# A change to a kernel

A Trainium2 kernel in Tile for eight cores. Each change is traced through the code before it is run; then its result is given, and at the end why.

## The inputs

From the reference program:

~~~python
kernel_name = 'mk_prb_d2_jaxref_r8_00fd4c'
~~~

The reference program's inputs, by name, type and shape, before any split over the cores:

~~~text
L0_attn_query: bfloat16 [2, 512, 256]
L0_attn_w_q: bfloat16 [256, 2048]
L0_attn_b_q: bfloat16 [2048]
L0_attn_w_k: bfloat16 [256, 2048]
L0_attn_b_k: bfloat16 [2048]
L0_attn_w_v: bfloat16 [256, 2048]
L0_attn_b_v: bfloat16 [2048]
L0_attn_w_o: bfloat16 [2048, 256]
L0_attn_b_o: bfloat16 [256]
L0_ffn_sim_matrix: bfloat16 [256, 32]
L0_ffn_gates: bfloat16 [32]
L0_ffn_w_q: bfloat16 [32, 64, 256]
L0_ffn_w_k: bfloat16 [32, 64, 256]
L0_ffn_w_v: bfloat16 [32, 64, 256]
L0_ffn_o_weights: bfloat16 [32, 64, 256]
L1_attn_Wq: bfloat16 [256, 256]
L1_attn_bq: bfloat16 [256]
L1_attn_Wk: bfloat16 [256, 256]
L1_attn_bk: bfloat16 [256]
L1_attn_Wv: bfloat16 [256, 256]
L1_attn_bv: bfloat16 [256]
L1_attn_Wo: bfloat16 [256, 256]
L1_attn_bo: bfloat16 [256]
L1_ffn_gate_weight: bfloat16 [8, 256]
L1_ffn_gate_up_proj: bfloat16 [8, 1024, 256]
L1_ffn_down_proj: bfloat16 [8, 256, 512]
~~~

## The kernel

This version passes the check below.

~~~python
import math
from contextlib import ExitStack, nullcontext
import ml_dtypes
import numpy as np
import concourse.bass as bass
import concourse.tile as tile
from concourse import mybir
from concourse.libnrt import (
    PhysicalAddress,
    get_dma_mask_from_physical,
    logical_to_physical_core_id,
)
BF = mybir.dt.bfloat16
F32 = mybir.dt.float32
U32 = mybir.dt.uint32
POOL = mybir.EngineType.Pool
ALU = mybir.AluOpType
ACTF = mybir.ActivationFunctionType
AX = mybir.AxisListType
NEG = -1e30
C8 = ("core_a", "core_b", "hbm")
C4 = ("core_b", "hbm")
def input_shard_spec():
    return {
        "L0_attn_query": ("core_a", None, None),
        "L0_attn_w_q": (None, C4),
        "L0_attn_b_q": (C4,),
        "L0_attn_w_k": (None, C4),
        "L0_attn_b_k": (C4,),
        "L0_attn_w_v": (None, C4),
        "L0_attn_b_v": (C4,),
        "L0_attn_w_o": (C4, None),
        "L1_ffn_gate_up_proj": (C8, None, None),
        "L1_ffn_down_proj": (C8, None, None),
    }
def _peers(arm):
    base = arm.logical - arm.logical % 8
    res = []
    for r in range(8):
        ph = logical_to_physical_core_id(base + r, arm.node_id_4)
        res.append((PhysicalAddress.from_phys(ph), get_dma_mask_from_physical(arm.pa.phys, ph)))
    return res
def _pick(masks, per):
    taken = 0
    res = [0] * len(masks)
    for k in sorted(range(len(masks)), key=lambda i: bin(masks[i]).count("1")):
        free = [e for e in range(16) if (masks[k] >> e) & 1 and not (taken >> e) & 1][:per]
        assert len(free) == per, (masks, per)
        res[k] = sum(1 << e for e in free)
        taken |= res[k]
    return res
def _consts():
    p = np.arange(128)
    ident = np.eye(128, dtype=np.float32)
    maskd = np.where(p[None, :] > p[:, None], NEG, 0.0).astype(np.float32)
    id2 = (p[:, None] % 64 == np.arange(64)[None, :]).astype(np.float32)
    id32 = (p[:, None] % 32 == np.arange(32)[None, :]).astype(np.float32)
    hm = (p[:, None] // 32 == (np.arange(64) // 16)[None, :]).astype(np.float32)
    blk4 = 0.25 * (p[:, None] // 16 == np.arange(4)[None, :]).astype(np.float32)
    cb = np.concatenate([ident, maskd, id2, id32, hm, blk4], axis=1).astype(ml_dtypes.bfloat16)
    inde = (p[:, None] // 4 == np.arange(32)[None, :]).astype(np.float32)
    tri = (np.arange(32)[None, :] < p[:, None] // 4).astype(np.float32)
    rm = (p[:, None] % 4 == np.arange(4)[None, :]).astype(np.float32)
    iota8 = np.tile(np.arange(8, dtype=np.float32)[None, :], (128, 1))
    par = 0.5 * np.stack([p < 64, p >= 64], axis=1).astype(np.float32)
    id33 = (p[:, None] == np.arange(33)[None, :]).astype(np.float32)
    cf = np.concatenate([inde, tri, rm, iota8, par, id33], axis=1).astype(np.float32)
    c = np.arange(224)
    maske = np.where(c[None, :] - 96 > (p % 32)[:, None], NEG, 0.0).astype(ml_dtypes.bfloat16)
    start = 2 ** (-2 ** (-(math.log2(16) - 3)))
    sl = np.array([start * start**i for i in range(16)], dtype=np.float32)
    parts = []
    rem = sl.astype(np.float64)
    for _ in range(3):
        s = rem.astype(np.float32).astype(ml_dtypes.bfloat16).astype(np.float64)
        parts.append(s)
        rem = rem - s
    qrow = np.zeros((6, 4, 4, 4, 32))
    for k in range(3):
        for g in range(4):
            for h in range(4):
                qrow[k, g, :, h, :] = parts[k][4 * g + h]
                qrow[3 + k, g, :, h, :] = parts[k][4 * g + h]
    krow = np.zeros((6, 2, 4, 2, 4, 32))
    for r in range(4):
        for n in range(4):
            pos = 128 * n + 32 * r + np.arange(32) - 511
            a = -256.0 * ((-pos) // 256)
            krow[0:3, n // 2, :, n % 2, r, :] = a
            krow[3:6, n // 2, :, n % 2, r, :] = pos - a
    qk = np.stack([qrow.reshape(6, 2048), krow.reshape(6, 2048)], axis=1).astype(ml_dtypes.bfloat16)
    return cb, cf, maske, qk
def kernel(tc, ins, outs):
    nc = tc.nc
    PE, ACT, DVE, GP, SP = nc.tensor, nc.scalar, nc.vector, nc.gpsimd, nc.sync
    ET = mybir.EngineType
    I = ins
    x = I["L0_attn_query"]
    out = outs[0]
    cb_np, cf_np, me_np, qk_np = _consts()
    cb_d = nc.inline_tensor(cb_np, name="cbd")
    cf_d = nc.inline_tensor(cf_np, name="cfd")
    me_d = nc.inline_tensor(me_np, name="med")
    qk_d = nc.inline_tensor(qk_np, name="qkd")
    XNS = 2200
    SC0 = 1.0 / math.sqrt(128.0)
    with (
        tc.sbuf_pool(name="sb", bufs=1) as sb,
        tc.sbuf_pool(name="wk", bufs=3) as wk,
        tc.psum_pool(name="psA", bufs=2) as psA,
        tc.psum_pool(name="psB", bufs=2) as psB,
        tc.psum_pool(name="psC", bufs=4) as psC,
        tc.manual_schedule(engines={ET.SP}),
    ):
        def T(shape, dt, name):
            return sb.tile(shape, dt, name=name)
        def two(shape, dt, name):
            return [T(shape, dt, name + "ab"[k]) for k in range(2)]
        recv1 = two([128, 2, 256], BF, "recv1")
        XT = two([128, 2, 2, 8, 32], BF, "XT")
        recvK = two([70, 4, 256], BF, "recvK")
        recvV = two([128, 2, 4, 65], BF, "recvV")
        recv3 = two([128, 4, 256], BF, "recv3")
        recv4 = two([64, 8, 256], BF, "recv4")
        xt = T([128, 4, 256], BF, "xt")
        xr = x[0].rearrange("(n p) c -> p n c", p=128)
        SP.dma_start(out=xt[:, 0:2, :], in_=xr[:, 0:2, :])
        ACT.dma_start(out=xt[:, 2:4, :], in_=xr[:, 2:4, :])
        cb = T([128, 420], BF, "cb")
        ACT.dma_start(out=cb[:], in_=cb_d[:, :])
        cf = T([128, 111], F32, "cf")
        brow = T([8, 128], BF, "brow")
        wsb = {}
        for nm in ("q", "k", "v"):
            wsb[nm] = T([128, 2, 512], BF, "w" + nm)
        SP.dma_start(out=wsb["q"][:], in_=I["L0_attn_w_q"].rearrange("(a p) f -> p a f", p=128))
        ACT.dma_start(out=wsb["k"][:], in_=I["L0_attn_w_k"].rearrange("(a p) f -> p a f", p=128))
        SP.dma_start(out=brow[0:4, :], in_=I["L0_attn_b_q"].rearrange("(h d) -> h d", d=128))
        SP.dma_start(out=brow[4:8, :], in_=I["L0_attn_b_v"].rearrange("(h d) -> h d", d=128))
        SP.dma_start(out=wsb["v"][:], in_=I["L0_attn_w_v"].rearrange("(a p) f -> p a f", p=128))
        simb = T([128, 2, 32], BF, "simb")
        SP.dma_start(out=simb[:], in_=I["L0_ffn_sim_matrix"].rearrange("(a p) e -> p a e", p=128))
        SP.dma_start(out=cf[:], in_=cf_d[:, :])
        gatb = T([128, 32], BF, "gatb")
        SP.dma_start(out=gatb[:], in_=I["L0_ffn_gates"].rearrange("(o e) -> o e", o=1).to_broadcast([128, 32]))
        for k in range(2):
            SP.dma_start(out=recvK[k][64:70].rearrange("p a b -> p (a b)"), in_=qk_d[:, 1, 1024 * k:1024 * k + 1024])
        brow1 = T([8, 64], BF, "brow1")
        for k, nm in enumerate(("bq", "bv")):
            SP.dma_start(out=brow1[4 * k:4 * k + 4, :], in_=I["L1_attn_" + nm].rearrange("(h d) -> h d", d=64))
        gw = T([8, 256], BF, "gw")
        SP.dma_start(out=gw[:], in_=I["L1_ffn_gate_weight"][:, :])
        bo = T([1, 2, 256], BF, "bo")
        SP.dma_start(out=bo[:, 0, :], in_=I["L0_attn_b_o"].rearrange("(o c) -> o c", o=1))
        SP.dma_start(out=bo[:, 1, :], in_=I["L1_attn_bo"].rearrange("(o c) -> o c", o=1))
        guT = T([128, 2, 1024], BF, "guT")
        dpT = T([128, 4, 256], BF, "dpT")
        for a in range(2):
            SP.dma_start_transpose(out=guT[:, a, :], in_=I["L1_ffn_gate_up_proj"][0][:, a * 128:(a + 1) * 128])
        for t in range(4):
            SP.dma_start_transpose(out=dpT[:, t, :], in_=I["L1_ffn_down_proj"][0][:, t * 128:(t + 1) * 128])
        wo = T([128, 4, 256], BF, "wo")
        SP.dma_start(out=wo[:], in_=I["L0_attn_w_o"].rearrange("(h p) f -> p h f", p=128))
        fv = T([128, 16, 256], BF, "fv")
        SP.dma_start(out=fv[:], in_=I["L0_ffn_w_v"].rearrange("e (s h) c -> (e s) h c", s=4))
        fo = T([128, 16, 256], BF, "fo")
        SP.dma_start(out=fo[:], in_=I["L0_ffn_o_weights"].rearrange("e (s h) c -> (e s) h c", s=4))
        jsp = SP.partition_id() % 4
        xo = two([64, 256], BF, "xo")
        xv = x[0].rearrange("(n j i) c -> n j i c", n=4, j=4)
        for n in range(4):
            SP.dma_start(out=xo[n // 2][32 * (n % 2):32 * (n % 2) + 32, :], in_=xv[n, bass.ds(jsp, 1)].rearrange("o i c -> (o i) c"))
        w1q = T([128, 2, 320], BF, "w1q")
        w1k = T([128, 2, 256], BF, "w1k")
        w1v = T([128, 2, 256], BF, "w1v")
        wo1 = T([64, 4, 256], BF, "wo1")
        for t, nm in ((w1k, "Wk"), (w1v, "Wv"), (w1q, "Wq")):
            SP.dma_start(out=t[:, :, 0:256], in_=I["L1_attn_" + nm].rearrange("(a p) f -> p a f", p=128))
        SP.dma_start(out=wo1[:], in_=I["L1_attn_Wo"].rearrange("(g p) f -> p g f", p=64))
        Qz = two([70, 4, 256], BF, "Qz")
        qkv = qk_d[:, 0, :].rearrange("p (g n c) -> p g n c", g=4, n=4)
        for k in range(2):
            SP.dma_start(out=Qz[k][64:70].rearrange("p g (n c) -> p g n c", n=2), in_=qkv[:, :, 2 * k:2 * k + 2, :])
        mask1 = T([128, 128], BF, "mask1")
        SP.dma_start(out=mask1[:], in_=me_d[:, bass.ds(96 - 32 * jsp, 128)])
        jdv = DVE.partition_id() % 4
        ident = cb[:, 0:128]
        maskd = cb[:, 128:256]
        id2 = cb[:, 256:320]
        id32 = cb[:, 320:352]
        hmk = cb[:, 352:416]
        blk4 = cb[0:64, 416:420]
        inde = cf[:, 0:32]
        tri = cf[:, 32:64]
        rm = cf[:, 64:68]
        iota8 = cf[:, 68:76]
        par = cf[:, 76:78]
        id33 = cf[0:33, 78:111]
        GP.memset(recv4[0][:], 0)
        warm = T([1, 1], F32, "warm")
        DVE.memset(warm[:], 0.0)
        ACT.activation(out=warm[:], in_=warm[:], func=ACTF.Exp)
        mh = T([128, 2], F32, "mh")
        GP.memset(mh[:], -0.5)
        mo = T([128, 1], F32, "mo")
        GP.memset(mo[:], -1.0)
        onesb = T([128, 128], BF, "onesb")
        DVE.memset(onesb[:], 1.0)
        onesf = T([128, 128], F32, "onesf")
        DVE.memset(onesf[:], 1.0)
        GP.memset(w1q[:, :, 256:320], 0)
        mv0 = T([128, 4, 2], F32, "mv0")
        rs0 = T([128, 4], F32, "rs0")
        xnb = T([128, 4, 256], BF, "xnb")
        xnT = T([128, 2, 512], BF, "xnT")
        def ln0_stats(hf):
            for t in (2 * hf, 2 * hf + 1):
                st = wk.tile([128, 6], F32, name="bnst")
                DVE.bn_stats(out=st[:], in_=xt[:, t, :])
                DVE.bn_aggr(out=mv0[:, t, :], in_=st[:])
            ve = T([128, 2], F32, "ve0%d" % hf)
            DVE.tensor_scalar(out=ve[:], in0=mv0[:, 2 * hf:2 * hf + 2, 1], scalar1=1e-5, scalar2=None, op0=ALU.add)
            GP.tensor_tensor(out=rs0[:, 2 * hf:2 * hf + 2], in0=ve[:], in1=mh[:], op=ALU.pow)
        def ln0_norm(hf):
            for t in (2 * hf, 2 * hf + 1):
                DVE.tensor_scalar(out=xnb[:, t, :], in0=xt[:, t, :], scalar1=mv0[:, t, 0:1], scalar2=rs0[:, t:t + 1], op0=ALU.subtract, op1=ALU.mult)
        def ln0_T(hf):
            pt = psB.tile([128, 2, 256], BF, name="tpb", tag="b")
            for a in range(2):
                for t in range(2):
                    PE.transpose(pt[:, a, t * 128:(t + 1) * 128], xnb[:, 2 * hf + t, a * 128:(a + 1) * 128], ident)
            DVE.tensor_copy(out=xnT[:, :, 256 * hf:256 * hf + 256], in_=pt[:])
        bT = T([128, 8], F32, "bT")
        bqs = T([128, 4], F32, "bqs")
        def bias0():
            pb = psC.tile([128, 8], BF, name="pbias", tag="c")
            PE.transpose(pb[:], brow[:], ident[0:8, 0:8])
            DVE.tensor_copy(out=bT[:], in_=pb[:])
            DVE.tensor_scalar(out=bqs[:], in0=bT[:, 0:4], scalar1=SC0, scalar2=None, op0=ALU.mult)
        qT = T([128, 4, 512], BF, "qT")
        kT = T([128, 4, 512], BF, "kT")
        vv = T([128, 4, 4, 129], BF, "vv")
        GP.memset(vv[:, :, :, 128:129], 1.0)
        def qk_proj(h, hf):
            c0 = 256 * hf
            pq = psC.tile([128, 512], F32, name="pq", tag="c")
            for k, nm in enumerate("qk"):
                for a in range(2):
                    PE.matmul(pq[:, 256 * k:256 * k + 256], lhsT=wsb[nm][:, a, h * 128:(h + 1) * 128], rhs=xnT[:, a, c0:c0 + 256], start=a == 0, stop=a == 1)
            yield
            ACT.activation(out=qT[:, h, c0:c0 + 256], in_=pq[:, 0:256], func=ACTF.Identity, bias=bqs[:, h:h + 1], scale=SC0)
            (DVE.tensor_copy if h % 2 else ACT.copy)(out=kT[:, h, c0:c0 + 256], in_=pq[:, 256:512])
            yield
        def v_proj(t):
            pv = psC.tile([128, 512], F32, name="pv", tag="c")
            for a in range(2):
                PE.matmul(pv[:], lhsT=xnT[:, a, t * 128:(t + 1) * 128], rhs=wsb["v"][:, a, :], start=a == 0, stop=a == 1)
            yield
            dst, src = vv[:, t, :, 0:128], pv[:].rearrange("p (h d) -> p h d", h=4)
            ACT.copy(out=dst, in_=src)
            yield
        OT = two([128, 4, 256], BF, "OT")
        class Unit:
            def mx(self):
                self.nm = wk.tile([128, 1], F32, name="nm", bufs=6)
                DVE.tensor_reduce(out=self.nm[:], in_=self.S[:, 0:self.N], axis=AX.X, op=ALU.max, negate=True)
            def e(self):
                N = self.N
                self.P = wk.tile([128, 512], BF, name="P", bufs=5)
                ACT.activation(out=self.P[:, 0:N], in_=self.S[:, 0:N], func=ACTF.Exp, bias=self.nm[:])
            def t1(self):
                N, pp, eng = self.N, self.pp, self.ev
                self.PT = wk.tile([128, 512], BF, name="PT", bufs=4)
                if eng:
                    ACT.copy(out=self.PT[:, 0:N], in_=pp[:, 0:N])
                else:
                    DVE.tensor_copy(out=self.PT[:, 0:N], in_=pp[:, 0:N])
        pos = {}
        sref = {}
        class U0(Unit):
            ev = 0
            def __init__(self, h, n):
                self.h, self.n, self.N = h, n, 128 * (n + 1)
            def s(self):
                h, n, N = self.h, self.n, self.N
                self.S = psA.tile([128, 512], F32, name="S", tag="a")
                sref[h, n] = PE.matmul(self.S[:, 0:N], lhsT=qT[:, h, n * 128:(n + 1) * 128], rhs=kT[:, h, 0:N], start=True, stop=True)
                PE.matmul(self.S[:, N - 128:N], lhsT=ident, rhs=maskd, start=False, stop=True, skip_group_check=True)
            def t0(self):
                pp = psB.tile([128, 512], BF, name="pp", tag="b")
                for kb in range(self.n + 1):
                    PE.transpose(pp[:, kb * 128:(kb + 1) * 128], self.P[:, kb * 128:(kb + 1) * 128], ident)
                self.pp = pp
            def p(self):
                h, n = self.h, self.n
                n2 = n % 2
                if n2 == 0:
                    pos[0] = psC.tile([128, 2, 129], F32, name="po", tag="c")
                po = pos[0]
                for kb in range(n + 1):
                    PE.matmul(po[:, n2, :], lhsT=self.PT[:, kb * 128:(kb + 1) * 128], rhs=vv[:, kb, h, :], start=kb == 0, stop=kb == n)
                if n2:
                    rr = wk.tile([128, 2], F32, name="rr")
                    DVE.reciprocal(out=rr[:], in_=po[:, :, 128])
                    self.O = wk.tile([128, 2, 128], BF, name="On", bufs=3)
                    if n == 1:
                        DVE.tensor_tensor(out=self.O[:], in0=po[:, :, 0:128], in1=rr[:].unsqueeze(2).to_broadcast([128, 2, 128]), op=ALU.mult)
                    else:
                        for k in range(2):
                            ACT.activation(out=self.O[:, k, :], in_=po[:, k, 0:128], func=ACTF.Copy, scale=rr[:, k:k + 1])
            def q(self):
                h, n = self.h, self.n
                if n % 2:
                    pt = psB.tile([128, 2, 128], BF, name="pot", tag="b")
                    for k in range(2):
                        PE.transpose(pt[:, k, :], self.O[:, k, :], ident)
                    dst = OT[n // 2][:, h, :].rearrange("p (j n i) -> p n j i", n=2, j=4)
                    src = pt[:].rearrange("p n (j i) -> p n j i", j=4)
                    if h % 2:
                        ACT.activation(out=dst, in_=src, func=ACTF.Identity, bias=bT[:, 4 + h:5 + h])
                    else:
                        DVE.tensor_scalar(out=dst, in0=src, scalar1=bT[:, 4 + h:5 + h], scalar2=None, op0=ALU.add)
        wvd = T([128, 2, 64], BF, "wvd")
        wodT = T([128, 2, 64], BF, "wodT")
        wod = T([64, 256], BF, "wod")
        cT = T([64, 128], BF, "cT")
        pool_op = [None]
        def gating():
            yield
            rsp = T([128, 4, 2], BF, "rsp")
            GP.tensor_copy(out=rsp[:, :, 0], in_=rs0[:])
            GP.tensor_tensor(out=rsp[:, :, 1], in0=rs0[:], in1=rsp[:, :, 0], op=ALU.subtract)
            mr = T([128, 4], F32, "mr")
            GP.tensor_tensor(out=mr[:], in0=rs0[:], in1=mv0[:, :, 0], op=ALU.mult)
            mrp = T([128, 4, 2], BF, "mrp")
            GP.tensor_copy(out=mrp[:, :, 0], in_=mr[:])
            GP.tensor_tensor(out=mrp[:, :, 1], in0=mr[:], in1=mrp[:, :, 0], op=ALU.subtract)
            sm = T([128, 2, 33], F32, "sm")
            simf = T([128, 2, 32], F32, "simf")
            GP.tensor_copy(out=simf[:], in_=simb[:])
            GP.tensor_tensor(out=sm[:, :, 0:32], in0=simb[:], in1=simb[:], op=ALU.mult)
            yield
            ps = psC.tile([128, 3, 2], F32, name="psr", tag="c")
            for a in range(2):
                for t in range(4):
                    PE.matmul(ps[:, a, :], lhsT=xt[:, t, a * 128:(a + 1) * 128], rhs=rsp[:, t, :], start=t == 0, stop=t == 3)
            for t in range(4):
                PE.matmul(ps[:, 2, :], lhsT=onesb[:], rhs=mrp[:, t, :], start=t == 0, stop=t == 3)
            yield
            s3 = T([128, 3], F32, "s3")
            DVE.tensor_reduce(out=s3[:], in_=ps[:], axis=AX.X, op=ALU.add)
            sr = T([128, 2], F32, "sr")
            GP.tensor_scalar(out=sr[:], in0=s3[:, 0:2], scalar1=s3[:, 2:3], scalar2=None, op0=ALU.subtract)
            GP.tensor_tensor(out=sm[:, :, 32], in0=sr[:], in1=sr[:], op=ALU.mult)
            srb = T([128, 2, 128], F32, "srb")
            for a in range(2):
                DVE.tensor_scalar(out=srb[:, a, :], in0=onesf[:], scalar1=sr[:, a:a + 1], scalar2=None, op0=ALU.mult)
            yield
            pn = psC.tile([128, 72], F32, name="pn", tag="c")
            for a in range(2):
                PE.matmul(pn[0:33, 64:65], lhsT=sm[:, a, :], rhs=onesf[:, 0:1], start=a == 0, stop=a == 1)
            for a in range(2):
                PE.matmul(pn[:, 0:32], lhsT=srb[:, a, :], rhs=simf[:, a, :], start=a == 0, stop=a == 1)
            yield
            nrm = T([33, 1], F32, "nrm")
            DVE.tensor_copy(out=nrm[:], in_=pn[0:33, 64:65])
            lg = T([128, 32], F32, "lg")
            DVE.tensor_copy(out=lg[:], in_=pn[:, 0:32])
            rn = T([33, 1], F32, "rn")
            GP.tensor_tensor(out=rn[:], in0=nrm[:], in1=mh[0:33, 0:1], op=ALU.pow)
            yield
            th = T([128, 32], F32, "th")
            yield
            ACT.activation(out=th[:], in_=gatb[:], func=ACTF.Tanh, scale=0.5)
            dg = T([33, 33], F32, "dg")
            GP.tensor_scalar(out=dg[:], in0=id33, scalar1=rn[:], scalar2=None, op0=ALU.mult)
            yield
            pr = psC.tile([128, 33], F32, name="prn", tag="c")
            PE.matmul(pr[:], lhsT=onesf[0:33, :], rhs=dg[:], start=True, stop=True)
            yield
            GP.tensor_scalar(out=th[:], in0=th[:], scalar1=0.5, scalar2=0.5, op0=ALU.mult, op1=ALU.add)
            rnb = T([128, 33], F32, "rnb")
            DVE.tensor_copy(out=rnb[:], in_=pr[:])
            tt = lambda o, i0, i1, op: GP.tensor_tensor(out=o, in0=i0, in1=i1, op=op)
            col = lambda nm: T([128, 1], F32, nm)
            GP.tensor_scalar(out=lg[:], in0=lg[:], scalar1=rnb[:, 32:33], scalar2=None, op0=ALU.mult)
            tt(lg[:], lg[:], rnb[:, 0:32], ALU.mult)
            tt(lg[:], lg[:], th[:], ALU.subtract)
            gr = T([128, 32], F32, "gr")
            GP.tensor_scalar(out=gr[:], in0=lg[:], scalar1=0.0, scalar2=None, op0=ALU.max)
            tmp = T([128, 32], F32, "gtmp")
            tt(tmp[:], lg[:], inde, ALU.mult)
            mk = T([128, 32], F32, "mk")
            GP.tensor_scalar(out=mk[:], in0=lg[:], scalar1=0.0, scalar2=None, op0=ALU.is_gt)
            yield
            yield
            nM, lc, ina, gc, ec = col("nM"), col("lc"), col("ina"), col("gc"), col("ec")
            DVE.tensor_reduce(out=nM[:], in_=gr[:], axis=AX.X, op=ALU.max, negate=True)
            DVE.tensor_reduce(out=lc[:], in_=tmp[:], axis=AX.X, op=ALU.add)
            yield
            GP.tensor_scalar(out=gc[:], in0=lc[:], scalar1=0.0, scalar2=None, op0=ALU.max)
            GP.tensor_scalar(out=ina[:], in0=nM[:], scalar1=0.0, scalar2=None, op0=ALU.is_ge)
            cg = T([128, 32], F32, "cg")
            GP.tensor_scalar(out=cg[:], in0=lg[:], scalar1=lc[:], scalar2=None, op0=ALU.is_gt)
            ce = T([128, 32], F32, "ce")
            GP.tensor_scalar(out=ce[:], in0=lg[:], scalar1=lc[:], scalar2=None, op0=ALU.is_equal)
            tt(ce[:], ce[:], tri, ALU.mult)
            tt(cg[:], cg[:], ce[:], ALU.add)
            er = T([128, 32], F32, "er")
            ACT.activation(out=er[:], in_=gr[:], func=ACTF.Exp, bias=nM[:])
            yield
            yield
            ACT.activation(out=ec[:], in_=gc[:], func=ACTF.Exp, bias=nM[:])
            tt(er[:], er[:], mk[:], ALU.mult)
            yield
            rank, dn, fb, mc = col("rank"), col("dn"), col("fb"), col("mc")
            DVE.tensor_reduce(out=rank[:], in_=cg[:], axis=AX.X, op=ALU.add)
            DVE.tensor_reduce(out=dn[:], in_=er[:], axis=AX.X, op=ALU.add)
            yield
            GP.tensor_scalar(out=dn[:], in0=ina[:], scalar1=16.0, scalar2=dn[:], op0=ALU.mult, op1=ALU.add)
            GP.tensor_scalar(out=fb[:], in0=rank[:], scalar1=16.0, scalar2=ina[:], op0=ALU.is_lt, op1=ALU.mult)
            GP.tensor_scalar(out=mc[:], in0=lc[:], scalar1=0.0, scalar2=fb[:], op0=ALU.is_gt, op1=ALU.max)
            yield
            DVE.reciprocal(out=dn[:], in_=dn[:])
            GP.tensor_scalar(out=ec[:], in0=ec[:], scalar1=mc[:], scalar2=dn[:], op0=ALU.mult, op1=ALU.mult)
            R = T([128, 4], BF, "R")
            pool_op[0] = GP.tensor_scalar(out=R[:], in0=rm, scalar1=ec[:], scalar2=None, op0=ALU.mult)
            yield
            xoT = T([128, 2, 4, 32], BF, "xoT")
            while (0, 2) not in sref:
                yield
            for k, (src, dst) in enumerate(((fv, wvd), (fo, wodT))):
                pw = psC.tile([128, 2, 16, 4], F32, name="pw", tag="c")
                for a in range(2):
                    for h in range(16):
                      with (tc.issue_after(sref[(0, 2)].ins) if k == a == h == 0 else nullcontext()):
                        PE.matmul(pw[:, a, h, :], lhsT=src[:, h, a * 128:(a + 1) * 128], rhs=R[:], start=True, stop=True)
                    yield
                    if a == 0:
                        DVE.tensor_copy(
                            out=xoT[:, k, :, :],
                            in_=xnT[:, k, :].rearrange("p (n j i) -> p n j i", n=4, j=4)[:, :, bass.ds(jdv, 1), :].rearrange("p n o i -> p n (o i)"),
                        )
                        yield
                DVE.tensor_copy(out=dst[:].rearrange("p a f -> p (a f)"), in_=pw[:].rearrange("p a h s -> p (a h s)"))
                yield
            pz = psC.tile([64, 256], BF, name="pz", tag="c")
            for a in range(2):
                PE.transpose(pz[:, a * 128:(a + 1) * 128], wodT[:, a, :], ident)
            yield
            DVE.tensor_copy(out=wod[:], in_=pz[:])
            yield
            pc = psC.tile([64, 128], F32, name="pc", tag="c")
            for a in range(2):
                PE.matmul(pc[:], lhsT=wvd[:, a, :], rhs=xoT[:, a, :, :].rearrange("p n i -> p (n i)"), start=a == 0, stop=a == 1)
            yield
            DVE.tensor_copy(out=cT[:], in_=pc[:])
            yield
        gwT = T([128, 2, 8], BF, "gwT")
        bT1 = T([64, 8], F32, "bT1")
        def ffn_prep():
            pgw = psC.tile([128, 32], BF, name="pgw", tag="c")
            for a in range(2):
                PE.transpose(pgw[:, 8 * a:8 * a + 8], gw[:, a * 128:(a + 1) * 128], ident[0:8, 0:8])
            PE.transpose(pgw[0:64, 16:24], brow1[:], ident[0:8, 0:8])
            yield
            DVE.tensor_copy(out=gwT[:].rearrange("p a e -> p (a e)"), in_=pgw[:, 0:16])
            DVE.tensor_copy(out=bT1[:], in_=pgw[0:64, 16:24])
            yield
        part = two([128, 2, 256], BF, "part")
        xT1 = two([128, 2, 64], BF, "xT1")
        for k in range(2):
            GP.memset(recvV[k][:, :, :, 64:65], 1.0)
        ysend = two([128, 4, 256], BF, "ysend")
        fin = two([64, 256], BF, "fin")
        x1 = two([64, 256], F32, "x1")
        OTc = two([64, 4, 64], BF, "OTc")
        Dw = two([128, 4, 64], BF, "Dw")
        cc = s1 = s2 = s3 = s4 = None
        stack = ExitStack()
        def open_collective():
            nonlocal cc, s1, s2, s3, s4
            tc.hold_ready_signals([list(range(8))], pool_op[0].ins)
            cc = stack.enter_context(tc.collective(
                replica_groups=[list(range(8))],
                shared_outs=[t[:] for t in (*recv1, *XT, *recv3, *recv4)],
                sems=8,
            ))
            s1, s2, s3, s4 = (cc.sems[2 * k:2 * k + 2] for k in range(4))
        def arms():
            for arm in tc.SwitchCoreId([POOL], n=256):
                yield arm.logical % 8, _peers(arm)
        def xfer(peer, mask, sem, pieces):
            d = lambda ap: bass.Dst(ap, rid=peer.rid, pnc=peer.pnc, write_sem=sem.sem)
            if len(pieces) == 1:
                return bass.RemoteDMATransfer(dma_engine_mask=mask, srcs=[pieces[0][0]], dsts=[d(pieces[0][1])], alu_op=0)
            return bass.RemoteDMATransfer(dma_engine_mask=mask, pieces=[([s], [d(t)]) for s, t in pieces], alu_op=0)
        last_op = [None]
        xtd_op = [None]
        d2_op = [None]
        def out_proj(hf):
            pp = psC.tile([128, 2, 256], F32, name="ppart", tag="c")
            for jp in range(2):
                for h in range(4):
                    last_op[0] = PE.matmul(pp[:, jp, :], lhsT=OT[hf][:, h, jp * 128:(jp + 1) * 128], rhs=wo[:, h, :], start=h == 0, stop=h == 3)
            yield
            ACT.copy(out=part[hf][:], in_=pp[:])
            for me, pr in arms():
                b, m = me - me % 4, me % 4
                ms = _pick([pr[b + k][1] for k in range(4)], 4)
                cc.remote_dma_fused([
                    xfer(pr[b + k][0], ms[k], s1[hf],
                         [(part[hf][64 * (k % 2):64 * (k % 2) + 64, k // 2, :], recv1[hf][64 * (m % 2):64 * (m % 2) + 64, m // 2, :])])
                    for k in range(4)])
            cc.wait_inc(s1[hf], 16, acquire=[recv1[hf][:]], expected_ns=XNS)
            yield
        stash = [None, None]
        def token_chain(hf, quick):
            px = psB.tile([64, 256], F32, name="px", tag="b")
            PE.matmul(px[:], lhsT=onesb[0:1, 0:64], rhs=bo[:, 0, :], start=True, stop=False)
            PE.matmul(px[:], lhsT=cT[:, 64 * hf:64 * hf + 64], rhs=wod[:], start=False, stop=False)
            for r in range(2):
                PE.matmul(px[:], lhsT=id2, rhs=recv1[hf][:, r, :], start=False, stop=r == 1)
            yield
            DVE.tensor_tensor(out=x1[hf][:], in0=px[:], in1=xo[hf][:], op=ALU.add)
            st = wk.tile([64, 6], F32, name="bnst1")
            DVE.bn_stats(out=st[:], in_=x1[hf][:])
            mv = T([64, 2], F32, "mv1%d" % hf)
            DVE.bn_aggr(out=mv[:], in_=st[:])
            ve = T([64, 1], F32, "ve1%d" % hf)
            DVE.tensor_scalar(out=ve[:], in0=mv[:, 1:2], scalar1=1e-5, scalar2=None, op0=ALU.add)
            rs = T([64, 1], F32, "rs1%d" % hf)
            GP.tensor_tensor(out=rs[:], in0=ve[:], in1=mh[0:64, 0:1], op=ALU.pow)
            if not quick:
                yield
                yield
            xh = wk.tile([64, 256], BF, name="xh", bufs=2)
            DVE.tensor_scalar(out=xh[:], in0=x1[hf][:], scalar1=mv[:, 0:1], scalar2=rs[:], op0=ALU.subtract, op1=ALU.mult)
            yield
            pt = psB.tile([128, 2, 64], BF, name="pt1", tag="b")
            for a in range(2):
                PE.transpose(pt[:, a, :], xh[:, a * 128:(a + 1) * 128], ident[0:64, 0:64])
            yield
            DVE.tensor_copy(out=xT1[hf][:], in_=pt[:])
            xTd = wk.tile([128, 2, 2, 64], BF, name="xTd", bufs=2)
            xtd_op[0] = ACT.copy(out=xTd[:], in_=pt[:].unsqueeze(2).to_broadcast([128, 2, 2, 64]))
            for me, pr in arms():
                ms = _pick([pr[k][1] for k in range(8)], 2)
                cc.remote_dma_fused([xfer(pr[k][0], ms[k], s2[hf], [(xT1[hf][:, a, 32 * n:32 * n + 32], XT[hf][:, a, n, me % 4 + 4 * (me // 4 != k // 4), :]) for a in range(2) for n in range(2)]) for k in range(8)])
            cc.wait_inc(s2[hf], 16, acquire=[XT[hf][:]], expected_ns=XNS)
            yield
            pq = psB.tile([128, 4, 64], F32, name="pq1", tag="b")
            for g in range(4):
                for a in range(2):
                    PE.matmul(pq[:, g, :], lhsT=w1q[:, a, g * 64:g * 64 + 128], rhs=xT1[hf][:, a, :], start=a == 0, stop=a == 1)
            yield
            stash[hf] = mv, rs, xh, xTd
            Q1 = wk.tile([64, 4, 64], BF, name="Q1", bufs=2)
            DVE.tensor_tensor(out=Q1[:], in0=pq[0:64, :, :], in1=bT1[:, 0:4].unsqueeze(2).to_broadcast([64, 4, 64]), op=ALU.add)
            for g in range(4):
                (DVE if g < 2 else GP).tensor_tensor(
                    out=Qz[hf][0:64, g, :].rearrange("p (n h i) -> p n h i", n=2, h=4),
                    in0=Q1[:, g, :].rearrange("p (n i) -> p n i", n=2).unsqueeze(2).to_broadcast([64, 2, 4, 32]),
                    in1=blk4.unsqueeze(1).unsqueeze(3).to_broadcast([64, 2, 4, 32]), op=ALU.mult)
            yield
        def router(hf):
            mv, rs, xh, xTd = stash[hf]
            xf = wk.tile([64, 256], F32, name="xf", bufs=2)
            with (tc.issue_after(d2_op[0].ins) if hf else nullcontext()):
                GP.tensor_scalar(out=xf[:], in0=x1[hf][:], scalar1=mv[:, 0:1], scalar2=rs[:], op0=ALU.subtract, op1=ALU.mult)
            xl = wk.tile([64, 256], BF, name="xl", bufs=2)
            GP.tensor_tensor(out=xl[:], in0=xf[:], in1=xh[:], op=ALU.subtract)
            yield
            yield
            pt2 = psB.tile([128, 2, 64], BF, name="pt2", tag="b")
            for a in range(2):
                PE.transpose(pt2[:, a, :], xl[:, a * 128:(a + 1) * 128], ident[0:64, 0:64])
            yield
            xTl = wk.tile([128, 2, 2, 64], BF, name="xTl", bufs=2)
            DVE.tensor_copy(out=xTl[:], in_=pt2[:].unsqueeze(2).to_broadcast([128, 2, 2, 64]))
            yield
            pr_ = psB.tile([128, 8], F32, name="prt", tag="b")
            for k, src in enumerate((xTd, xTl)):
                for a in range(2):
                    PE.matmul(pr_[:], lhsT=src[:, a, :, :].rearrange("p d t -> p (d t)"), rhs=gwT[:, a, :], start=k == 0 and a == 0, stop=k == 1 and a == 1)
            yield
            nm = lambda s: s + str(hf)
            lr = T([128, 8], F32, nm("lr"))
            DVE.tensor_copy(out=lr[:], in_=pr_[:])
            mx = T([128, 8], F32, nm("mx"))
            DVE.max(out=mx[:], in_=lr[:])
            ix = T([128, 8], U32, nm("ix"))
            DVE.max_index(out=ix[:], in_max=mx[:], in_values=lr[:])
            ixf = T([128, 2], F32, nm("ixf"))
            DVE.tensor_copy(out=ixf[:], in_=ix[:, 0:2])
            dl = T([128, 1], F32, nm("dl"))
            DVE.tensor_tensor(out=dl[:], in0=mx[:, 1:2], in1=mx[:, 0:1], op=ALU.subtract)
            yield
            e2 = T([128, 1], F32, nm("e2"))
            with tc.issue_after(xtd_op[0].ins):
                ACT.activation(out=e2[:], in_=dl[:], func=ACTF.Exp)
            yield
            ww = T([128, 2], F32, nm("ww"))
            d2 = T([128, 1], F32, nm("d2"))
            d2_op[0] = GP.tensor_scalar(out=d2[:], in0=e2[:], scalar1=1.0, scalar2=None, op0=ALU.add)
            GP.tensor_tensor(out=ww[:, 0:1], in0=d2[:], in1=mo[:], op=ALU.pow)
            GP.tensor_tensor(out=ww[:, 1:2], in0=e2[:], in1=ww[:, 0:1], op=ALU.mult)
            o1 = T([128, 4, 2], F32, nm("o1"))
            o1f = o1[:].rearrange("p a b -> p (a b)")
            o2 = T([128, 8], F32, nm("o2"))
            GP.tensor_scalar(out=o1f, in0=iota8, scalar1=ixf[:, 0:1], scalar2=ww[:, 0:1], op0=ALU.is_equal, op1=ALU.mult)
            GP.tensor_scalar(out=o2[:], in0=iota8, scalar1=ixf[:, 1:2], scalar2=ww[:, 1:2], op0=ALU.is_equal, op1=ALU.mult)
            GP.tensor_tensor(out=o1f, in0=o1f, in1=o2[:], op=ALU.add)
            os0 = T([128, 4], F32, nm("os0"))
            GP.tensor_scalar(out=os0[:], in0=o1[:, :, 0], scalar1=par[:, 0:1], scalar2=None, op0=ALU.mult)
            os1 = T([128, 4], F32, nm("os1"))
            GP.tensor_scalar(out=os1[:], in0=o1[:, :, 1], scalar1=par[:, 1:2], scalar2=None, op0=ALU.mult)
            GP.tensor_tensor(out=os1[:], in0=os1[:], in1=os0[:], op=ALU.add)
            for ep in range(4):
                GP.tensor_scalar(out=Dw[hf][:, ep, :], in0=id2, scalar1=os1[:, ep:ep + 1], scalar2=None, op0=ALU.mult)
            yield
        def kv(hf):
            pk = psC.tile([128, 2, 256], F32, name="pk1", tag="c")
            for gp in range(2):
                for a in range(2):
                  with (tc.issue_after(last_op[0].ins) if hf == 0 and gp == a == 0 else nullcontext()):
                    PE.matmul(pk[:, gp, :], lhsT=w1k[:, a, gp * 128:(gp + 1) * 128], rhs=XT[hf][:, a, :, 0:4, :], start=a == 0, stop=a == 1)
            pv = psC.tile([128, 2, 256], F32, name="pv1", tag="c")
            for n in range(2):
                for a in range(2):
                  with (tc.issue_after(last_op[0].ins) if hf == 0 and n == a == 0 else nullcontext()):
                    PE.matmul(pv[:, n, :], lhsT=XT[hf][:, a, n, 0:4, :].rearrange("p r i -> p (r i)"), rhs=w1v[:, a, :], start=a == 0, stop=a == 1)
            yield
            rk = recvK[hf][0:64].rearrange("p (a b) c -> p b a c", b=2)
            for k in range(2):
                (DVE.tensor_copy if k else ACT.copy)(out=rk[:, k], in_=pk[64 * k:64 * k + 64])
            ACT.copy(out=recvV[hf][:, :, :, 0:64], in_=pv[:].rearrange("p n (g d) -> p n g d", g=4))
            yield
        def ffn1(hf):
            hT = wk.tile([128, 4, 512], BF, name="hT", bufs=2)
            for it in range(4):
                pgt = psC.tile([128, 512], F32, name="pgt", tag="c")
                with (tc.issue_after(last_op[0].ins) if hf == 0 and it == 0 else nullcontext()):
                  for a in range(2):
                    PE.matmul(pgt[:], lhsT=guT[:, a, it * 128:(it + 1) * 128], rhs=XT[hf][:, a].rearrange("p n s i -> p s n i"), start=a == 0, stop=a == 1)
                put = psC.tile([128, 512], F32, name="put", tag="c")
                for a in range(2):
                    PE.matmul(put[:], lhsT=guT[:, a, 512 + it * 128:512 + (it + 1) * 128], rhs=XT[hf][:, a].rearrange("p n s i -> p s n i"), start=a == 0, stop=a == 1)
                yield
                th = wk.tile([128, 512], BF, name="th", bufs=3)
                ACT.activation(out=th[:], in_=pgt[:], func=ACTF.Tanh, scale=0.5)
                sg = wk.tile([128, 512], BF, name="sg", bufs=3)
                DVE.scalar_tensor_tensor(out=sg[:], in0=th[:], scalar=1.0, in1=pgt[:], op0=ALU.add, op1=ALU.mult)
                DVE.tensor_tensor(out=hT[:, it, :], in0=put[:], in1=sg[:], op=ALU.mult)
                yield
            for rp in range(2):
                py = psC.tile([128, 2, 256], F32, name="py", tag="c")
                for r in range(2):
                    for it in range(4):
                        PE.matmul(py[:, r, :], lhsT=hT[:, it, (2 * rp + r) * 128:(2 * rp + r + 1) * 128], rhs=dpT[:, it, :], start=it == 0, stop=it == 3)
                yield
                ACT.copy(out=ysend[hf][:, 2 * rp:2 * rp + 2, :], in_=py[:])
                if rp == 0:
                    yield
            for me, pr in arms():
                ms = _pick([pr[k][1] for k in range(8)], 2)
                cc.remote_dma_fused([
                    xfer(pr[k][0], ms[k], s3[hf],
                         [(ysend[hf][64 * (k % 2):64 * (k % 2) + 64, (k % 4) // 2 + 2 * (k // 4 != me // 4), :], recv3[hf][64 * (me % 2):64 * (me % 2) + 64, me // 2, :])])
                    for k in range(8)])
            cc.wait_inc(s3[hf], 16, acquire=[recv3[hf][:]], expected_ns=XNS)
            yield
        class U1(Unit):
            @property
            def ev(self):
                return 1
            def __init__(self, g, n):
                self.g, self.n, self.N = g, n, 128 * (n + 1)
            def s(self):
                g, n, N = self.g, self.n, self.N
                hf, n2 = n // 2, n % 2
                self.S = psA.tile([128, 512], F32, name="S1", tag="a")
                for k in range(hf + 1):
                    c1 = 256 if k < hf else N
                    PE.matmul(self.S[:, 256 * k:c1], lhsT=Qz[hf][:, g, n2 * 128:(n2 + 1) * 128], rhs=recvK[k][:, g, 0:c1 - 256 * k], start=True, stop=True)
                PE.matmul(self.S[:, N - 128:N], lhsT=ident, rhs=mask1[:], start=False, stop=True, skip_group_check=True)
            def t0(self):
                pp = psB.tile([128, 512], BF, name="pp1", tag="b")
                for kb in range(self.n + 1):
                    PE.transpose(pp[:, kb * 128:(kb + 1) * 128], self.P[:, kb * 128:(kb + 1) * 128], ident)
                self.pp = pp
            def p(self):
                g, n = self.g, self.n
                hf, n2 = n // 2, n % 2
                if n2 == 0:
                    pos[4] = psC.tile([128, 2, 65], F32, name="po1", tag="c")
                po = pos[4]
                for kb in range(n + 1):
                    PE.matmul(po[:, n2, :], lhsT=self.PT[:, kb * 128:(kb + 1) * 128], rhs=recvV[kb // 2][:, kb % 2, g, :], start=kb == 0, stop=kb == n)
                if n2:
                    rr = wk.tile([128, 2], F32, name="rr1")
                    DVE.reciprocal(out=rr[:], in_=po[:, :, 64])
                    self.O = wk.tile([128, 2, 64], BF, name="Om")
                    for k in range(2):
                        DVE.scalar_tensor_tensor(out=self.O[:, k, :], in0=po[:, k, 0:64], scalar=rr[:, k:k + 1], in1=hmk, op0=ALU.mult, op1=ALU.mult)
            def q(self):
                g, n = self.g, self.n
                if n % 2:
                    pcm = psB.tile([64, 64], F32, name="pcm", tag="b")
                    for k in range(2):
                        PE.matmul(pcm[:, 32 * k:32 * k + 32], lhsT=self.O[:, k, :], rhs=id32, start=True, stop=True)
                    ACT.activation(out=OTc[n // 2][:, g, :], in_=pcm[:], func=ACTF.Identity, bias=bT1[:, 4 + g:5 + g])
        def final(hf):
            pf = psC.tile([64, 256], F32, name="pf", tag="c")
            PE.matmul(pf[:], lhsT=onesb[0:1, 0:64], rhs=bo[:, 1, :], start=True, stop=False)
            for e in range(4):
                PE.matmul(pf[:], lhsT=Dw[hf][:, e, :], rhs=recv3[hf][:, e, :], start=False, stop=False)
            for g in range(4):
                PE.matmul(pf[:], lhsT=OTc[hf][:, g, :], rhs=wo1[:, g, :], start=False, stop=g == 3)
            yield
            DVE.tensor_tensor(out=fin[hf][:], in0=pf[:], in1=x1[hf][:], op=ALU.add)
            for me, pr in arms():
                cc.remote_dma_fused([xfer(pr[0][0], pr[0][1], s4[hf], [(fin[hf][:, :], recv4[hf][:, me, :])])])
                if me == 0:
                    cc.wait_inc(s4[hf], 96, acquire=[recv4[hf][:]], expected_ns=XNS)
            for a in range(2):
                for n in range(2):
                    (ACT if a and hf else SP).dma_start(
                        out=out[a].rearrange("(n j i) c -> n i j c", n=4, j=4)[2 * hf + n],
                        in_=recv4[hf][32 * n:32 * n + 32, 4 * a:4 * a + 4, :])
            yield
        with tc.manual_schedule(engines={ET.PE, ET.DVE, ET.Pool}):
            wz = T([128, 512], BF, "wz")
            DVE.memset(wz[:], 0)
            DVE.memset(recv4[1][:], 0)
            pz = psC.tile([128, 512], F32, name="warm", tag="c")
            for k in range(10):
                PE.matmul(pz[:], lhsT=wz[:, 0:128], rhs=wz[:], start=True, stop=True)
            ln0_stats(0)
            ln0_stats(1)
            ln0_norm(0)
            ln0_norm(1)
            ln0_T(0)
            bias0()
            for _ in qk_proj(0, 0):
                pass
            ln0_T(1)
        units = [U0(h, n) for h in range(4) for n in (0, 1)] + [U0(h, n) for h in range(4) for n in (2, 3)]
        units += [None] * 5
        units += [U1(g, n) for g in range(4) for n in (0, 1)] + [U1(g, n) for g in range(4) for n in (2, 3)]
        tasks = []
        def call(f, *a):
            def g():
                f(*a)
                yield
            return g()
        def qkv_rest():
            yield from qk_proj(1, 0)
            yield from v_proj(0)
            yield from qk_proj(2, 0)
            yield from v_proj(1)
            yield from qk_proj(3, 0)
            yield from v_proj(2)
            yield from qk_proj(0, 1)
            yield from v_proj(3)
            for h in (1, 2, 3):
                yield from qk_proj(h, 1)
        at = {
            0: [("qkv", ()), ("gating", ())],
            10: [("prep", ())],
            12: [("op", (0,))],
            15: [("tok", (0, False))],
            20: [("op", (1,)), ("kv", (0,))],
            21: [("ffn", (0,))],
            24: [("rt", (0,))],
            23: [("tok", (1, False))],
            27: [("kv", (1,))],
            28: [("ffn", (1,))],
            29: [("rt", (1,))],
            34: [("fin", (0,))],
            41: [("fin", (1,))],
        }
        L = len(units)
        total = L + 4
        def stage(k, nm):
            if 0 <= k < L and units[k] is not None:
                getattr(units[k], nm)()
        opened = []
        def step():
            for t in list(tasks):
                try:
                    next(t)
                except StopIteration:
                    tasks.remove(t)
        r = 0
        while r < total or tasks or r <= max(at):
            for f, a in at.get(r, ()):
                fn = dict(qkv=qkv_rest, gating=gating, prep=ffn_prep, op=out_proj, tok=token_chain, kv=kv, rt=router, ffn=ffn1, fin=final, open=open_collective)[f]
                tasks.append(call(fn, *a) if f == "open" else fn(*a))
            step()
            if pool_op[0] is not None and not opened:
                open_collective()
                opened.append(1)
            stage(r - 1, "mx")
            stage(r - 1, "e")
            stage(r - 3, "p")
            stage(r - 4, "q")
            stage(r, "s")
            stage(r - 2, "t0")
            step()
            stage(r - 2, "t1")
            r += 1
        stack.close()
~~~

## The check

Each version is built for the chip and then run in the instruction-level simulator with its race detector on. The run must end, and the outputs must be finite and agree with the reference within bounds. A version can fail by a data race, a semaphore race, a deadlock, NaN or inf, wrong values, a read of memory that it has not written, or a refusal by the build. The simulator fills memory that was never written with NaN and refuses most reads of bytes that still belong to an earlier tile. Tile gives a tile its slot at its first write; tiles of one tag take their slots in the order in which the code first writes them, while other ready work may be reordered; a deadlock over slots is found when the kernel is built.

## Change 1, to the kernel above

~~~diff
--- before.py
+++ after.py
@@ -427,13 +427,13 @@
             pool_op[0] = GP.tensor_scalar(out=R[:], in0=rm, scalar1=ec[:], scalar2=None, op0=ALU.mult)
             yield
             xoT = T([128, 2, 4, 32], BF, "xoT")
-            while (0, 2) not in sref:
+            while (0, 3) not in sref:
                 yield
             for k, (src, dst) in enumerate(((fv, wvd), (fo, wodT))):
                 pw = psC.tile([128, 2, 16, 4], F32, name="pw", tag="c")
                 for a in range(2):
                     for h in range(16):
-                      with (tc.issue_after(sref[(0, 2)].ins) if k == a == h == 0 else nullcontext()):
+                      with (tc.issue_after(sref[(0, 3)].ins) if k == a == h == 0 else nullcontext()):
                         PE.matmul(pw[:, a, h, :], lhsT=src[:, h, a * 128:(a + 1) * 128], rhs=R[:], start=True, stop=True)
                     yield
                     if a == 0:
@@ -519,12 +519,13 @@
             px = psB.tile([64, 256], F32, name="px", tag="b")
             PE.matmul(px[:], lhsT=onesb[0:1, 0:64], rhs=bo[:, 0, :], start=True, stop=False)
             PE.matmul(px[:], lhsT=cT[:, 64 * hf:64 * hf + 64], rhs=wod[:], start=False, stop=False)
+            PE.matmul(px[:], lhsT=ident[0:64, 0:64], rhs=xo[hf][:], start=False, stop=False)
             for r in range(2):
                 PE.matmul(px[:], lhsT=id2, rhs=recv1[hf][:, r, :], start=False, stop=r == 1)
             yield
-            DVE.tensor_tensor(out=x1[hf][:], in0=px[:], in1=xo[hf][:], op=ALU.add)
             st = wk.tile([64, 6], F32, name="bnst1")
-            DVE.bn_stats(out=st[:], in_=x1[hf][:])
+            DVE.bn_stats(out=st[:], in_=px[:])
+            ACT.copy(out=x1[hf][:], in_=px[:])
             mv = T([64, 2], F32, "mv1%d" % hf)
             DVE.bn_aggr(out=mv[:], in_=st[:])
             ve = T([64, 1], F32, "ve1%d" % hf)
@@ -535,7 +536,7 @@
                 yield
                 yield
             xh = wk.tile([64, 256], BF, name="xh", bufs=2)
-            DVE.tensor_scalar(out=xh[:], in0=x1[hf][:], scalar1=mv[:, 0:1], scalar2=rs[:], op0=ALU.subtract, op1=ALU.mult)
+            DVE.tensor_scalar(out=xh[:], in0=px[:], scalar1=mv[:, 0:1], scalar2=rs[:], op0=ALU.subtract, op1=ALU.mult)
             yield
             pt = psB.tile([128, 2, 64], BF, name="pt1", tag="b")
             for a in range(2):
~~~

### Trace

1. Hunks in order.
 - `gating`: the loop guard and the `issue_after` target move from `sref[(0, 2)]` to `sref[(0, 3)]`. This touches the times of `pw`, `pz` and `pc` (psC, tag c, 4 slots) and of `xoT`, `wod`, `cT`.
 - `token_chain`: one added matmul `ident[0:64, 0:64]` by `xo[hf]` into `px` (psB, tag b, 2 slots, [64, 256] F32, 1 KiB).
 - The DVE add is removed. `bn_stats` reads `px`, and `ACT.copy` writes `x1[hf]`.
 - `xh` reads `px` in place of `x1`, after two more yields.

2. Is `cT` still written in the code before `token_chain(0)` reads it at r=15? Each r has two steps, a and b. `gating` starts at 0a; counting its yields, `R` and `pool_op` come at 8b. At 9a the guard is tested. Unit 8 is (0,2) and unit 9 is (0,3); `stage(r, "s")` for unit 9 runs between 9a and 9b. The old guard passed at 9a; the new one passes at 9b.

3. From 9b, one segment per step:
 - `pw` k=0: matmuls a=0 at 9b, `xoT` at 10a, a=1 at 10b, `wvd` at 11a.
 - k=1: 11b, 12a, 12b, `wodT` at 13a.
 - `pz` 13b, `wod` 14a, `pc` 14b, `cT` 15a.

 The `tok` task is appended at r=15 and its first segment also runs in 15a. `for t in list(tasks)` goes in list order, and `gating` was appended at r=0, so `DVE.tensor_copy(out=cT[:], in_=pc[:])` is traced first. The margin is zero, yet the order is right.

4. Can the shifted `pw` exhaust psC? `qkv_rest` has 11 projections, each holding a bank from a to b, the last in r=10. `po` of units 6 and 7 lives from r=9 to r=10. At 10a, live: `po`, `pw`, `pq`, and `pgw` from `prep`: 4 of 4. `po` ends at stage p of r=10; `pq` and `pgw` are emptied at 10b, `pw` at 11a. The old order had the same four at 10a. At r=12, `pw`, `po` and `ppart` make three. Every release depends on code already traced, so no slot cycle forms.

5. Could the new edge close a cycle? S(0,3) needs `qT`, `kT` for head 0 (qk_proj(0,1), r=6) and a psA slot freed by an earlier exp. None needs `pw`, `wod` or `cT`. `pool_op` is set at 8b as before, so `open_collective` still runs in r=9.

6. Does the longer life of `px` block psB? hf=0: `px` 15a, stats 15b, extra yield 16a, `xh` 16b, `pt1` 17a. In r=15, `pot` of unit 11 is written and read within q, then `pp` of unit 13 goes from t0 to t1. In r=16, q of unit 12 does nothing and `pp` of unit 14 is the second live tile. Peak two.
 hf=1: `px` 23a to 24b; units 19 and 20 are None, and `pp1` of units 21 and 22 come one per r. The router's `pt2` comes at 25a. Peak two again. `xh` needs `px`, `mv` and `rs` alone, none of them behind a later tag-b tile.

7. Is the new matmul legal and right? Contraction 64 partitions from 0, output 64 by 256, bf16 operands, as with the `cT` matmul. It sits between `start=True` and the last `stop`, so it accumulates. `xo` is filled by two 32-row DMAs per half before the loop. A bf16 value times 1.0 summed in fp32 gives the old residual sum up to rounding.

8. Two engines now read `px`: DVE `bn_stats`, ACT copy, DVE `xh`. The Trainium skill's PSUM page says that even two reads of one bank and quadrant by different engines collide. Tile serializes same-bank pairs of two engines within a tensor, so these are ordered. DVE has one PSUM tensor input in each, within the one-input rule; `mv` and `rs` are scalars in SBUF.

9. Who reads `x1`? `router` on GP and `final` on DVE, both traced after the ACT copy, which writes all 64 by 256 F32 elements. GP reads SBUF, not `px`. `xl = xf - xh` still uses the same values.

10. No fault was found. The riskiest access is the read of `cT` at 15a; the task order, with `cT`'s copy traced just before it, closes it. The psB overlap stays at two slots. The forecast is a pass.

Verdict before the run: it passes the check (chance of passing: 88 in 100).

### Result

The version passed the check.

## Why change 1 passed

A near version read memory that it had not written, or went out of bounds:

~~~text
concourse.bass_interp.WorkerFailure: Worker process crashed during simulation: 1 (exit code 1), 2 (exit code 1), 3 (exit code 1), 4 (exit code 1), 5 (exit code 1), 6 (exit code 1), 7 (exit code 1), 8 (exit code 1)
Worker 1 raised RuntimeError: Attempt to read data for sbuf tensor cT_219 (id: 63) accessed memory that's uninitialized
(The other workers' errors are in this exception's `raised`, and on stderr.)
~~~

From that version to this one:

~~~diff
--- before.py
+++ after.py
@@ -428,5 +428,5 @@
             yield
             xoT = T([128, 2, 4, 32], BF, "xoT")
-            while (1, 2) not in sref:
+            while (0, 3) not in sref:
                 yield
             for k, (src, dst) in enumerate(((fv, wvd), (fo, wodT))):
@@ -434,5 +434,5 @@
                 for a in range(2):
                     for h in range(16):
-                      with (tc.issue_after(sref[(1, 2)].ins) if k == a == h == 0 else nullcontext()):
+                      with (tc.issue_after(sref[(0, 3)].ins) if k == a == h == 0 else nullcontext()):
                         PE.matmul(pw[:, a, h, :], lhsT=src[:, h, a * 128:(a + 1) * 128], rhs=R[:], start=True, stop=True)
                     yield
@@ -520,10 +520,11 @@
             PE.matmul(px[:], lhsT=onesb[0:1, 0:64], rhs=bo[:, 0, :], start=True, stop=False)
             PE.matmul(px[:], lhsT=cT[:, 64 * hf:64 * hf + 64], rhs=wod[:], start=False, stop=False)
+            PE.matmul(px[:], lhsT=ident[0:64, 0:64], rhs=xo[hf][:], start=False, stop=False)
             for r in range(2):
                 PE.matmul(px[:], lhsT=id2, rhs=recv1[hf][:, r, :], start=False, stop=r == 1)
             yield
-            DVE.tensor_tensor(out=x1[hf][:], in0=px[:], in1=xo[hf][:], op=ALU.add)
             st = wk.tile([64, 6], F32, name="bnst1")
-            DVE.bn_stats(out=st[:], in_=x1[hf][:])
+            DVE.bn_stats(out=st[:], in_=px[:])
+            ACT.copy(out=x1[hf][:], in_=px[:])
             mv = T([64, 2], F32, "mv1%d" % hf)
             DVE.bn_aggr(out=mv[:], in_=st[:])
@@ -536,5 +537,5 @@
                 yield
             xh = wk.tile([64, 256], BF, name="xh", bufs=2)
-            DVE.tensor_scalar(out=xh[:], in0=x1[hf][:], scalar1=mv[:, 0:1], scalar2=rs[:], op0=ALU.subtract, op1=ALU.mult)
+            DVE.tensor_scalar(out=xh[:], in0=px[:], scalar1=mv[:, 0:1], scalar2=rs[:], op0=ALU.subtract, op1=ALU.mult)
             yield
             pt = psB.tile([128, 2, 64], BF, name="pt1", tag="b")
~~~

The weakest place is the first read of `cT`. `token_chain(0)` enters at r=15 and traces `lhsT=cT[:, 64 * hf:64 * hf + 64]` in the first `step()` of that round. The `gating` generator must trace `DVE.tensor_copy(out=cT[:], in_=pc[:])` earlier.

The line that sets this is `while (0, 3) not in sref:`. Unit (0,3) is index 9, so `sref` gains it between the two steps of r=9. The guard then passes in the second step. Eleven segments later, counting the passing one as zero, `cT` is written in the first step of r=15. `step()` walks `list(tasks)` in append order, and `gating` was appended at r=0, so the write is traced just before the read.

The near version has `while (1, 2) not in sref:`. Unit (1,2) is index 10, so every later segment slips one round and the `cT` write is traced in the first step of r=16. The read at r=15 is then traced with no earlier writer and has nothing to wait for. Its message agrees: worker 1's read of "sbuf tensor cT_219" met memory that is "uninitialized". All eight workers crashed, and the errors of the other seven are not printed. The rule, that a read-after-write dependency forms only on writes already traced, follows from the code's order and fits the message.

On a chip. No chip run of this version is shown, and a pass in the simulator leaves that open.

The trace in hindsight. Step 2 poses the deciding question, and step 3 answers it: the count from 9b to "`cT` 15a" recounts correctly, as does step 2's `R` at 8b. With the near guard the same count gives 16a, which the failing run bears out. The zero margin named there is real: one round more breaks it.

Step 4's four live tag-c tiles at 10a (`po`, `pw`, `pq`, `pgw`) recount correctly, and the successful build settles that doubt. Step 5's open question of a cycle through the new edge is settled too.

To carry over. When a change delays a generator that fills a buffer, count its yields to the write and compare that with the round in which the reading task is traced, and within one step use the task list's append order. One round of slip can put the read ahead of its only write.
